# A change to a kernel

A Trainium2 kernel in raw Bass. Each change is traced through the code before it is run; then its result is given, and at the end why.

## The inputs

From the reference program:

~~~python
kernel_name = 'mk_xattn_ffn_d1_seqx_r2_b9cb98'
~~~

The reference program's inputs, by name, type and shape:

~~~text
x: float32 [16, 512, 512]
ctx_1024: float32 [16, 120, 512]
L0_xattn_Wq: float32 [512, 512]
L0_xattn_Wk: float32 [512, 512]
L0_xattn_Wv: float32 [512, 512]
L0_xattn_Wo: float32 [512, 512]
L0_ffn_w_gate: float32 [1536, 512]
L0_ffn_w_up: float32 [1536, 512]
L0_ffn_w_down: float32 [512, 1536]
~~~

## The kernel

This version passes the check below. Parts that the changes do not touch are left out, as marked.

~~~python
import numpy as np
import concourse.bass as bass
from concourse import mybir
from contextlib import ExitStack
FP32 = mybir.dt.float32
FP16 = mybir.dt.float16
I16 = mybir.dt.int16
I32 = mybir.dt.int32
ALU = mybir.AluOpType
ACT = mybir.ActivationFunctionType
AX = mybir.AxisListType
B, S, D, NH, SK, F = 16, 512, 512, 16, 120, 1536
NO = F // 128
NU = 4 * B
NC = 3 * B
QMAX = 32767.0
QS = 4.0
MS = 64.0
SM_SCALE = 1.0 / (float(np.sqrt(32.0)) * QS * QS)
TOP = 16384.0
# ... lines 21 to 27 stand in the diff
NW, ND, NJ = 36, 12, 36
NCONST = 8
def kv_at(s):
    first = sum(n for t, n in KV_STEPS.items() if t < s)
    return range(first, first + KV_STEPS.get(s, 0))
def rotations():
    out = []
    for s in range(-1, NU):
        if s >= 0:
            out.append(("q", s))
        out += [("k", i) for i in kv_at(s) if i % 8 < 4]
    return out
ROTS = rotations()
# ... lines 41 to 49 stand in the diff
    with stack:
        def sem(name):
            return stack.enter_context(nc.semaphore(name))
        def sems(name, n):
            return [sem(f"{name}{i}") for i in range(n)]
        def sbuf(st, name, shape, dt=FP32):
            return st.enter_context(nc.sbuf_tensor(name, shape, dt))
        def sbufs(st, name, n, shape, dt=FP32):
            return [sbuf(st, f"{name}{i}", shape, dt) for i in range(n)]
        PB = stack.enter_context(nc.psum_tensor("banks", [128, 8, 512], FP32))
        bank = [PB[:, i, :] for i in range(8)]
        BQ_, BO_, BP_, BS_ = bank[4], bank[5], bank[6], bank[7]
        id32 = sbuf(stack, "id32", [128, 128])
        amx = sbuf(stack, "amx", [128, 64])
        mv2 = sbuf(stack, "mv2", [128, 64, 2])
        rs2 = sbuf(stack, "rs2", [128, 64])
# ... lines 66 to 70 left out
        XC = sbuf(stack, "XC", [128, 2, 4, 512], FP16)
        XD = sbufs(stack, "XD", 2, [128, 2, 4, 512], FP16)
        WT0 = W0[:].rearrange("p (t a k o) -> p t a k o", t=NO, a=2, k=4)
# ... lines 74 to 77 left out
        s_wld = sems("s_wld", 4)
# ... lines 79 to 106 left out
        s_qe = sem("s_qe")
        s_qw = sems("s_qw", 2)
        s_rm1 = sem("s_rm1")
        s_rm2 = sem("s_rm2")
        s_radd = sem("s_radd")
        s_sm = sem("s_sm")
        s_mx = sem("s_mx")
        s_mt = sem("s_mt")
        s_mte = sem("s_mte")
        s_c1 = sem("s_c1")
        s_p = sem("s_p")
        s_pv = sem("s_pv")
        s_sum = sem("s_sum")
        s_a = sem("s_a")
        s_rc = sem("s_rc")
        s_rg = sem("s_rg")
# ... lines 123 to 129 stand in the diff
        s_xr = sems("s_xr", 2)
        s_o = sem("s_o")
        s_x1 = sem("s_x1")
        s_x1d = sems("s_x1d", 2)
        s_st2 = sem("s_st2")
        s_mv2 = sem("s_mv2")
        s_rs2 = sem("s_rs2")
        s_da = sem("s_da")
        s_ld = sems("s_ld", 2)
        s_jld = sems("s_jld", 3)
        s_wv1 = sem("s_wv1")
        s_wv2 = sem("s_wv2")
        s_ds = sem("s_ds")
        s_dap = sem("s_dap")
        s_dun = sem("s_dun")
        s_dt = sem("s_dt")
# ... lines 146 to 150 left out
        s_xl = sems("s_xl", 2)
# ... lines 152 to 155 left out
        s_xb = sems("s_xb", 2)
        s_xo = sems("s_xo", 2)
# ... lines 158 to 161 left out
        s_ob = sems("s_ob", 3)
        s_gr = sem("s_gr")
        s_gl = sems("s_gl", 2)
        s_gq = sem("s_gq")
        s_gqd = sems("s_gqd", 2)
# ... lines 167 to 175 left out
        s_al = sems("s_al2", 3)
        s_bl = sems("s_bl", 3)
# ... lines 178 to 188 left out
        s_dxr = sems("s_dxr", 2)
        s_dy = sem("s_dy")
        s_dyd = sems("s_dyd", 2)
        s_g = sem("s_g")
        s_ga = sem("s_ga")
        st = stack.enter_context(ExitStack())
        WQ = sbuf(st, "WQ", [128, 2, 4, 512], FP16)
        WO = XC
# ... lines 197 to 200 left out
        wpart = (WK, WV, WQ, WO)
# ... lines 202 to 212 left out
        vun = sbuf(st, "vun", [128, 4])
        qsc = sbuf(st, "qsc", [128, 1])
        X, ST = XA[0], XA[1][:].rearrange("p j d -> p (j d)").bitcast(FP16).rearrange("p (a j d) -> p a j d", a=2, j=4)
        XT = [a[:].rearrange("p a j (k t) -> p a j k t", t=128) for a in XD]
        KR = [W0[:, 3840 * g:3840 * g + 3840].bitcast(FP32).rearrange("p (c n) -> p c n", c=4) for g in range(3)]
        KR.append(sbuf(st, "KR3", [128, 4, 4 * SK]))
        V = sbuf(st, "V", [128, B, 512])
        QE, QW = sbufs(st, "QE", 2, [128, 512]), sbufs(st, "QW", 2, [128, 512])
        QR = sbufs(st, "QR", 8, [128, 512])
        MX = sbuf(st, "MX", [128, 4, 4, 32])
        MT = sbuf(st, "MT", [128, 512], FP16)
        P = sbuf(st, "P", [128, 4, 512])
        A = sbuf(st, "A", [128, 6, 512])
        RC = sbuf(st, "RC", [128, 512])
        RG = sbuf(st, "RG", [128, 64])
        RB = sbufs(st, "RB", 2, [128, 512])
        AH = sbufs(st, "AH", 2, [128, 2, 4, 512], FP16)
# ... lines 230 to 236 stand in the diff
        f32 = lambda a: a.rearrange("p a k n -> p (a k n)").bitcast(FP32).rearrange("p (k n) -> p k n", k=4)
        WLD = [A[:, 0:4, :], P[:], f32(XD[1][:]), RX[:]]
        CX = f32(AH[0][:])
        CS = AH[1]
# ... lines 241 to 246 stand in the diff
        w_li = RW[:, 1024:1280].bitcast(I16)
        w_hl = RW[:, 1280:1792].bitcast(FP16).rearrange("p (a n) -> p a n", a=2)
        w_sc = [RW[:, 1792:1858], RW[:, 1858:1924]]
        def w_source(k):
            if k < 24:
                return (w_gate, w_up)[k // 12][(k % 12) * 128:(k % 12 + 1) * 128, :]
            r, c = divmod(k - 24, 3)
            return w_down[r * 128:(r + 1) * 128, c * 512:(c + 1) * 512]
        def w_home(k):
            return wt_d[k // 12, k % 12]
        def x1_rows(b):
            return x[b].rearrange("(p j) d -> p j d", j=4)
        def kv_bank(i):
            return 5 if i >= 29 or i % 2 == 0 else 6
        def kv_empty(e, i):
            if i % 8 < 4:
                e.wait_ge(s_qe, ROT["k", i] + 1)
# ... lines 264 to 277 left out
            if g == 1:
                e.wait_ge(s_wlo, 2)
            if g == 2:
                e.wait_ge(s_v, 4)
            e.dma_start_transpose(CT4[g].rearrange("p a j (k t) -> p (a j k) t", t=128),
                                  CS[:].rearrange("p a j d -> p (a j d)")).then_inc(s_ct, 16)
        def sp_x_load(e, b):
            if b:
                e.wait_ge(s_xlo, 2 * b)
            e.dma_start(X[:], x1_rows(b)).then_inc(s_x, 16)
        def sp_x_turn(e, b):
            e.wait_ge(s_xlo, 2 * b + 2)
            if b == 1:
                e.wait_ge(s_wlo, 3)
            if b >= 2:
# ... lines 293 to 305 stand in the diff
            e.wait_ge(s_cx, 16)
            e.dma_start(WLD[0], wk.rearrange("(k p) e -> p k e", p=128)).then_inc(s_wld[0], 16)
            sp_x_load(e, 0)
            e.wait_ge(s_wld[0], 16)
            e.dma_start(WLD[1], wv.rearrange("(k p) e -> p k e", p=128)).then_inc(s_wld[1], 16)
            for a, t in ((ck, cosk), (sk, sink)):
                e.dma_start(a[:], t).then_inc(s_tab, 16)
            e.dma_start(WLD[2], wq.rearrange("(k p) e -> p k e", p=128)).then_inc(s_wld[2], 16)
            for a, t in ((cq, cosq), (sq, sinq)):
                e.dma_start(a[:], t).then_inc(s_tab, 16)
            sp_ctx_turn(e, 0)
            sp_ctx_load(e, 1)
            sp_swap(e, 0, 4 * SK)
            sp_swap(e, 1, 4 * SK)
            sp_x_turn(e, 0)
            sp_x_load(e, 1)
            sp_ctx_turn(e, 1)
            sp_ctx_load(e, 2)
            sp_swap(e, 2, 4 * SK)
# ... lines 325 to 350 stand in the diff
                    if i % 8 < 4:
                        sp_swap(e, ROT["k", i], 4 * SK)
                if s == 0:
                    sp_ctx_turn(e, 2)
                    sp_ctx_load(e, 3)
                if s == 3:
                    sp_ctx_turn(e, 3)
# ... lines 358 to 366 stand in the diff
                    sp_x_load(e, b + 2)
                for k in range(12):
                    if w_step(k) == s:
                        if k == 0:
                            e.wait_ge(s_v, 16)
                        if k >= 2:
                            e.wait_ge(s_wl, k - 1)
                        e.dma_start(w_ld[k % 2], w_source(k)).then_inc(s_ld[k % 2], 16)
# ... lines 375 to 382 stand in the diff
                                          wt_d[0, t].rearrange("o a i -> o (a i)")).then_inc(s_wt0, 16)
                if s == 64:
                    for i in range(2):
                        if i == 0:
                            e.wait_ge(s_xlo, 2 * B)
                        else:
                            e.wait_ge(s_xt, 16 * B)
                        e.wait_ge(s_x1d[0], 32 * (i + 1))
                        e.wait_ge(s_x1d[1], 32 * (i + 1))
                        e.dma_start(XA[i][:], x1_d[i]).then_inc(s_xl[i], 16)
        def pe_amax(e, n):
            if n == 0:
                e.wait_ge(s_id, 16)
            e.wait_ge(s_am, n + 1)
            e.transpose(PB[0:1, AMAX_BANK[n], 0:128], amc[:, n:n + 1], id32[:]).then_inc(s_at, 1)
# ... lines 398 to 402 left out
        def pe_kv(e, i):
            g, r = divmod(i, 8)
            pk = bank[kv_bank(i)]
# ... lines 406 to 422 left out
        def pe_scores(e, u):
            b, c = divmod(u, 4)
            g0, bb = divmod(b, 4)
            if u + 4 < NU:
                e.wait_ge(s_mx, u + 5)
            else:
                e.wait_ge(s_mx, NU)
                e.wait_ge(s_p, u)
            if c == 0:
                e.wait_ge(s_mte, b + 1)
            if u == 0:
                e.wait_ge(s_sel, 2)
            for g in range(4):
                e.matmul(PB[0:SK, g, :], KR[g0][32 * g:32 * g + 32, c, bb * SK:(bb + 1) * SK], QR[u % 8][32 * g:32 * g + 32, :],
# ... lines 437 to 439 left out
            t.then_inc(s_c1, 1)
        def pe_queries(e, u):
            b, c = divmod(u, 4)
            if u % 4 == 3 and u >= 7:
                e.wait_ge(s_mte, (u - 3) // 4)
            elif u:
                e.wait_ge(s_qe, ROT["q", u - 1] + 1)
# ... lines 447 to 457 left out
        def pe_largest(e, u):
            b, c = divmod(u, 4)
            g0, bb = divmod(b, 4)
            e.wait_ge(s_radd, ROT["q", u] + 1)
            e.wait_ge(s_radd, ROT["k", 8 * g0 + c] + 1)
            if u >= 5:
                e.wait_ge(s_p, u - 4)
            elif u:
                e.wait_ge(s_mx, u)
            if u == 0:
                e.wait_ge(s_cu, 12)
            for j in range(4):
                for g in range(4):
                    t = e.matmul(PB[:, g, j * SK:(j + 1) * SK], QR[u % 8][32 * g:32 * g + 32, j * 128:(j + 1) * 128],
                                 KR[g0][32 * g:32 * g + 32, c, bb * SK:(bb + 1) * SK], start=True, stop=True)
            t.then_inc(s_sm, 1)
        def pe_turn_largest(e, b):
            e.wait_ge(s_qe, ROT["q", min(NU - 1, 4 * b + 6)] + 1)
            e.wait_ge(s_mx, 4 * b + 4)
            for j in range(4):
                t = e.transpose(BQ_[:, j * 128:(j + 1) * 128], MX[:, j, :, :].rearrange("p g r -> p (g r)"), id32[:])
# ... lines 479 to 485 stand in the diff
                e.wait_ge(s_vu, 3)
            if j == 0:
                e.wait_ge(s_alo, 4 * b + 4)
# ... lines 489 to 495 stand in the diff
        def pe_values(e, u):
            b, c = divmod(u, 4)
            e.wait_ge(s_p, u + 1)
            if u:
                e.wait_ge(s_a, u)
            else:
                kv_empty(e, 27)
            if c == 0:
                e.wait_ge(s_ve, b + 1)
            for g in range(4):
                h = 4 * c + g
                t = e.matmul(BP_[32 * g:32 * g + 32, :], V[0:SK, b, h * 32:h * 32 + 32], P[0:SK, g, :], start=True, stop=True)
            t.then_inc(s_pv, 1)
            if c == 0 and b >= 1:
                e.wait_ge(s_rc, b)
# ... lines 511 to 513 left out
        def pe_attention(e):
# ... lines 515 to 529 left out
            for s in range(NSTEP):
                b, c = divmod(s, 4)
                kv = list(kv_at(s))
                amax = {0: 5, 2: 6, 9: 7, 10: 8}.get(s)
                if 0 <= s - 7 < NU:
                    pe_scores(e, s - 7)
                if s < NU:
                    pe_queries(e, s)
                if amax is not None:
                    if amax == 7:
                        kv_empty(e, 31)
                    pe_amax(e, amax)
                for i in kv[:1]:
                    pe_kv(e, i)
                if 0 <= s - 2 < NU:
                    pe_largest(e, s - 2)
                if amax is not None:
                    pe_amax_all(e, amax)
                if c == 2 and 0 <= b - 1 < B:
# ... lines 549 to 556 stand in the diff
            e.wait_ge(s_wsc, 2 * n + 2)
            if n == 3:
                e.wait_ge(s_k, 16)
            e.activation(wpart[n][:, 0, :, :], WLD[n], ACT.Copy, scale=wsc[:, n, 3:4]).then_inc(s_whi, 1)
        def act_ctx(e, g):
            e.wait_ge(s_cu, 4 * g + 2)
            if g == 0:
                e.wait_ge(s_const, NCONST)
            else:
                e.wait_ge(s_ct, 16 * g)
            e.activation(CS[0:SK, 0, :, :], CX[0:SK], ACT.Copy, scale=cun[0:SK, g, 1:2]).then_inc(s_chi, 1)
        def act_rope_in(e, n):
            if n >= 4:
                before = n - 4 if n < 6 else n - 2
                e.wait_ge(s_rm1, before + 1)
                e.wait_ge(s_qw[n % 2], 32 * (before // 2 + 1))
        def act_kv(e, i):
            g, r = divmod(i, 8)
            if r < 4:
                n = ROT["k", i]
# ... lines 577 to 579 left out
                e.activation(qe(n)[:, 0:4 * SK], bank[kv_bank(i)][:, 0:4 * SK], ACT.Copy, scale=cun[:, g, 2:3]).then_inc(s_qe, 1)
            else:
                e.wait_ge(s_v, 4 * g + r - 3)
                e.wait_ge(s_cu, 4 * g + 4)
                e.activation(V[0:SK, 4 * g + r - 4, :], bank[kv_bank(i)][0:SK, :], ACT.Copy, scale=cun[0:SK, g, 3:4]).then_inc(s_ve, 1)
# ... lines 585 to 595 left out
        def act_attention(e):
# ... lines 597 to 608 left out
            for s in range(NSTEP):
                b, c = divmod(s, 4)
                kv = list(kv_at(s))
                u = s - 7
                if 0 <= u < NU:
                    e.wait_ge(s_c1, u + 1)
# ... lines 615 to 619 left out
                if s < NU:
                    n = ROT["q", s]
# ... lines 622 to 630 left out
                for u in normal_at(s):
                    nb, nc_ = divmod(u, 4)
                    e.wait_ge(s_an, u + 1)
                    if nb >= 2:
                        e.wait_ge(s_o, 4 * (nb - 2) + 4)
                    elif u == 0:
                        e.wait_ge(s_v, 16)
                        e.wait_ge(s_ct, 64)
                    e.activation(AH[nb % 2][:, 0, nc_, :], A[:, u % 6, :], ACT.Copy).then_inc(s_ah, 1)
                if c == 2 and 0 <= b - 1 < B:
                    e.wait_ge(s_mt, b)
                    if b >= 2:
                        e.wait_ge(s_c1, 4 * (b - 2) + 4)
                    e.activation(MT[:], BQ_, ACT.Copy, scale=1.0 / MS).then_inc(s_mte, 1)
# ... lines 645 to 654 left out
                for k in range(12):
                    if w_step(k) + 2 == s:
                        e.wait_ge(s_wx, 2 * k + 2)
                        if k >= 1:
                            e.wait_ge(s_ws, 16 * k)
                        e.activation(w_hl[:, 0, :], w_ld[k % 2], ACT.Copy).then_inc(s_wh, 1)
                u = s - 7
                if 0 <= u < NU:
                    e.wait_ge(s_pv, u + 1)
                    if u >= 6:
                        e.wait_ge(s_alo, u - 5)
                    elif u == 0:
                        e.wait_ge(s_wlo, 1)
                    e.activation(A[:, u % 6, :], BP_, ACT.Copy).then_inc(s_a, 1)
                if c == 2 and 0 <= b - 2 < B:
                    e.wait_ge(s_sum, 4 * (b - 2) + 4)
# ... lines 671 to 676 stand in the diff
        def dve_ctx_max(e, g):
            e.wait_ge(s_cx, 16 * (g + 1))
            if g == 0:
                e.wait_ge(s_const, NCONST)
            n = AMAX.index(f"ctx{g}")
            e.tensor_reduce(amc[0:SK, n:n + 1], CX[0:SK], AX.XY, ALU.max, apply_absolute_value=True).then_inc(s_am, 1)
        def dve_ctx_unit(e, g):
            n = AMAX.index(f"ctx{g}")
            e.wait_ge(s_ab, n + 1)
            e.tensor_scalar(cun[:, g, 0:1], PB[:, AMAX_BANK[n], 128:129], 1.0 / TOP, 1e-30, ALU.mult, ALU.max).then_inc(s_cu, 1)
            e.wait_ge(s_cu, 4 * g + 1)
            e.reciprocal(cun[:, g, 1:2], cun[:, g, 0:1]).then_inc(s_cu, 1)
        def dve_ctx_low(e, g):
            e.wait_ge(s_chi, g + 1)
            e.wait_ge(s_cu, 4 * g + 2)
            e.scalar_tensor_tensor(CS[0:SK, 1, :, :].rearrange("p j d -> p (j d)"), CX[0:SK].rearrange("p j d -> p (j d)"),
# ... lines 693 to 713 left out
        def dve_rope_add(e, n):
            what, i = ROTS[n]
            e.wait_ge(s_rm2, n + 1)
            if what == "q":
                e.tensor_tensor(QR[i % 8][:], QR[i % 8][:], QW[n % 2][:], ALU.add).then_inc(s_radd, 1)
            else:
                g, r = divmod(i, 8)
                e.tensor_tensor(KR[g][:, r, :], KR[g][:, r, :], QW[n % 2][:, 0:4 * SK], ALU.add).then_inc(s_radd, 1)
        def dve_x_stats(e, b):
            e.wait_ge(s_x, 16 * (b + 1))
            if b >= 2:
                e.wait_ge(s_lmv, b - 1)
            for j in range(4):
                e.bn_stats(st1[b % 2][:, j, :], X[:, j, :]).then_inc(s_lst, 1)
            e.wait_ge(s_lst, 4 * b + 4)
            if b >= 2:
                e.wait_ge(s_lnb, b - 1)
            for j in range(4):
                t = e.bn_aggr(mv1[b % 2][:, j, :], st1[b % 2][:, j, :])
            t.then_inc(s_lmv, 1)
        def dve_x_shift(e, b):
            q = rs1[b % 2]
            e.wait_ge(s_lrs, 2 * b + 2)
            e.scalar_tensor_tensor(q[:, 4:8], mv1[b % 2][:, :, 0], -1.0, q[:, 0:4], ALU.mult, ALU.mult).then_inc(s_lnb, 1)
        def dve_x_low(e, b):
            for h in range(2):
# ... lines 740 to 745 stand in the diff
        def dve_w_scale(e, k, ld, s_, n, q):
            e.wait_ge(s_, n)
            if k >= 2:
                e.wait_ge(s_wx, 2 * k - 2)
            e.tensor_reduce(q[:, 0:16], v3(ld), AX.X, ALU.max, apply_absolute_value=True).then_inc(s_wv1, 1)
            e.wait_ge(s_wv1, k + 1)
            e.tensor_scalar(q[:, 16:32], q[:, 0:16], 1.0 / 7.0, 1e-12, ALU.mult, ALU.max).then_inc(s_wv2, 1)
            e.wait_ge(s_wv2, 6 * k + 1)
            e.tensor_reduce(q[:, 64:65], q[:, 16:32], AX.X, ALU.max).then_inc(s_wv2, 1)
            e.wait_ge(s_wv2, 6 * k + 2)
            e.tensor_scalar(uns[:, k:k + 1], q[:, 64:65], 1.0 / WTOP, None, ALU.mult).then_inc(s_wv2, 1)
            e.wait_ge(s_wv2, 6 * k + 3)
            e.reciprocal(q[:, 65:66], uns[:, k:k + 1]).then_inc(s_wv2, 1)
            e.wait_ge(s_wv2, 6 * k + 4)
            e.tensor_scalar(q[:, 48:64], q[:, 16:32], q[:, 65:66], None, ALU.mult).then_inc(s_wv2, 1)
            e.reciprocal(q[:, 32:48], q[:, 16:32]).then_inc(s_wv2, 1)
# ... lines 762 to 768 left out
        def dve_attention(e):
# ... lines 770 to 772 left out
            e.tensor_scalar(selM[:], m4[:].unsqueeze(2).to_broadcast([128, 4, SK]), -MS, None, ALU.mult).then_inc(s_sel, 1)
# ... lines 774 to 793 left out
            dve_w_max(e, 2)
            dve_ctx_low(e, 1)
            dve_amax(e, 4)
            dve_w_unit_of(e, 2)
            e.wait_ge(s_wsc, 5)
            e.tensor_scalar(qsc[:], wsc[:, 2, 2:3], 1.0 / XS, None, ALU.mult).then_inc(s_qsc, 1)
            dve_rope_add(e, 0)
            dve_rope_add(e, 1)
            dve_w_low(e, 2)
            dve_rope_add(e, 2)
            dve_ctx_max(e, 2)
            dve_amax(e, 5)
            dve_ctx_unit(e, 2)
            dve_kv_units(e, 2)
            dve_x_stats(e, 1)
# ... lines 809 to 823 stand in the diff
                    dve_rope_add(e, ROT["q", s - 1])
                    for i in kv_at(s - 1):
# ... lines 826 to 848 stand in the diff
                if 0 <= u < NU:
                    mb, mc = divmod(u, 4)
                    e.wait_ge(s_sm, u + 1)
                    if u == 0:
                        e.wait_ge(s_const, NCONST)
                    if mc == 0 and mb:
                        e.wait_ge(s_mt, mb)
                    e.tensor_reduce(MX[:, :, :, mc].rearrange("p j g -> p g j"),
                                    PB[:, 0:4, 0:4 * SK].rearrange("p g (j s) -> p g j s", j=4), AX.X, ALU.max).then_inc(s_mx, 1)
                if s == 0:
                    dve_ctx_low(e, 2)
                if s == 1:
                    dve_ctx_max(e, 3)
                if s == 2:
                    dve_ctx_unit(e, 3)
                    dve_kv_units(e, 3)
# ... lines 865 to 871 left out
                    dve_v_max(e, 3)
                    e.wait_ge(s_vmx, 4)
                    e.tensor_reduce(amc[:, 8:9], vmx[:], AX.X, ALU.max).then_inc(s_am, 1)
                if s == 10:
                    e.wait_ge(s_ab, 9)
                    e.tensor_scalar(vun[:, 0:1], PB[:, AMAX_BANK[8], 128:129], 1.0 / TOP, 1e-30, ALU.mult, ALU.max).then_inc(s_vu, 1)
                    e.wait_ge(s_vu, 1)
                    e.reciprocal(vun[:, 1:2], vun[:, 0:1]).then_inc(s_vu, 1)
                    e.wait_ge(s_wsc, 7)
                    e.tensor_scalar(vun[:, 2:3], vun[:, 0:1], wsc[:, 3, 2:3], None, ALU.mult).then_inc(s_vu, 1)
                    dve_w_low(e, 3)
                if c == 3 and 0 <= b - 2 < B:
                    e.wait_ge(s_rl, 16 * (b - 1))
                    if b == 2:
                        e.wait_ge(s_vu, 2)
# ... lines 887 to 892 stand in the diff
                    dve_x_low(e, b + 1)
                if c == 3 and 2 <= b + 2 < B:
                    dve_x_stats(e, b + 2)
                for k in range(12):
                    if w_step(k) + 1 == s:
                        q = w_sc[k % 2]
                        dve_w_scale(e, k, w_ld[k % 2], s_ld[k % 2], 16 * (k // 2 + 1), q)
                        dve_w_levels(e, k, w_ld[k % 2], w_li, q[:, 32:48], q[:, 48:64])
                if s in (68, 69):
                    dve_normal(e, s - 68)
            e.wait_ge(s_rs2, 2 * B)
            e.tensor_tensor(xmx[:], xmx[:], mv2[:, :, 0], ALU.subtract).then_inc(s_da, 1)
            e.tensor_tensor(xmn[:], mv2[:, :, 0], xmn[:], ALU.subtract).then_inc(s_da, 1)
            e.wait_ge(s_da, 2)
            e.tensor_tensor(xmx[:], xmx[:], xmn[:], ALU.max).then_inc(s_da, 1)
# ... lines 908 to 915 left out
            e.wait_ge(s_x1d[0], 16 * (NU // 2))
            e.wait_ge(s_x1d[1], 16 * (NU // 2))
            e.tensor_scalar(uns[:, 0:12], uns[:, 0:12], gm[:, 0:1], None, ALU.mult).then_inc(s_g, 1)
        def pool_rope_cosine(e, n):
            what, i = ROTS[n]
            if what == "q":
                v, to, cc = (lambda a: a[:]), QR[i % 8][:], cq[:]
            else:
                v = lambda a: a[:, 0:4 * SK].rearrange("p (b s) -> p b s", b=4)
                to = KR[i // 8][:, i % 8, :].rearrange("p (b s) -> p b s", b=4)
                cc = ck[:].unsqueeze(1).to_broadcast([128, 4, SK])
# ... lines 927 to 929 left out
            if what == "q" and i >= 8:
                e.wait_ge(s_c1, i - 7)
            e.tensor_tensor(to, v(qe(n)), cc, ALU.mult).then_inc(s_rm1, 1)
        def pool_rope_sine(e, n):
            what, i = ROTS[n]
            if what == "q":
                v, ss = (lambda a: a[:]), sq[:]
            else:
                v, ss = (lambda a: a[:, 0:4 * SK].rearrange("p (b s) -> p b s", b=4)), sk[:].unsqueeze(1).to_broadcast([128, 4, SK])
            e.wait_ge(s_qw[n % 2], 32 * (n // 2 + 1))
            e.tensor_tensor(v(QW[n % 2]), v(QW[n % 2]), ss, ALU.mult).then_inc(s_rm2, 1)
        def pool_deviation(e, b):
# ... lines 942 to 945 left out
            e.tensor_scalar(q[:, 0:4], mv1[b % 2][:, :, 1], 1e-5, 1.0, ALU.add, ALU.mult).then_inc(s_lrs, 1)
            e.wait_ge(s_lrs, 2 * b + 1)
            e.tensor_tensor(q[:, 0:4], q[:, 0:4], mh[:], ALU.pow).then_inc(s_lrs, 1)
        def pool_attention(e):
# ... lines 950 to 957 left out
            e.wait_ge(s_const, 7)
            e.memset(AH[1][96:128].rearrange("p a j d -> p (a j d)").bitcast(FP32), 0.0).then_inc(s_const, 1)
            e.wait_ge(s_const, NCONST)
            pool_deviation(e, 0)
            pool_rope_cosine(e, 0)
            pool_rope_sine(e, 0)
            pool_rope_cosine(e, 1)
            pool_rope_sine(e, 1)
            pool_rope_cosine(e, 2)
            pool_rope_sine(e, 2)
            pool_deviation(e, 1)
            pool_rope_cosine(e, 3)
            pool_rope_sine(e, 3)
            for s in range(NSTEP):
                b, c = divmod(s, 4)
# ... lines 973 to 992 stand in the diff
                    e.wait_ge(s_rs2, 2 * ob + 1)
                    e.tensor_tensor(q, q, mh[:], ALU.pow).then_inc(s_rs2, 1)
                for k in range(12):
                    if w_step(k) + 2 == s:
                        e.wait_ge(s_wh, k + 1)
                        e.tensor_tensor(w_hl[:, 1, :], w_ld[k % 2], w_hl[:, 0, :], ALU.subtract).then_inc(s_wl, 1)
            e.wait_ge(s_g, 1)
            e.partition_all_reduce(gm[:, 15:16], gm[:, 14:15], 128, bass.bass_isa.ReduceOp.max).then_inc(s_ga, 1)
        def dve_normal(e, i):
            e.wait_ge(s_xl[i % 2], 16 * (i // 2 + 1))
            e.wait_ge(s_rs2, 2 * i + 2)
            for j in range(4):
                e.tensor_scalar(XA[i % 2][:, j, :], XA[i % 2][:, j, :], mv2[:, 4 * i + j, 0:1], rs2[:, 4 * i + j:4 * i + j + 1],
                                ALU.subtract, ALU.mult).then_inc(s_qn, 1)
        st.close()
# ... lines 1008 to 1011 left out
        st = stack.enter_context(ExitStack())
        WT = [WT0, sbuf(st, "WT1", [128, NO, 2, 4, 128], FP16)]
        XI = XD[0][:, 0, :, :].bitcast(I16)
        XB = sbufs(st, "XB", 2, [128, 2, 4, 4, 128], FP16)
        OB = sbufs(st, "OB", 3, [128, 4, 512])
# ... lines 1017 to 1057 left out
        def sp_gate(e):
# ... lines 1059 to 1062 left out
            for i in range(B):
                if i + 1 < B:
                    sp_levels(e, i + 1)
                if i + 2 < B:
                    e.wait_ge(s_qi, i + 1)
                    e.dma_start(XA[i % 2][:], x1_d[i + 2]).then_inc(s_xl[i % 2], 16)
                for m in range(3 * i, 3 * i + 3):
# ... lines 1070 to 1073 left out
                    if 16 <= m < 16 + NO:
# ... lines 1075 to 1080 left out
        def pe_product(e, w, i, ot):
            k = 12 * B * w + NO * i + ot
            pk = bank[k % 8]
            if ot == 0:
                e.wait_ge(s_xb[i % 2], 16 * (8 * w + i // 2 + 1))
                if i == 0:
                    e.wait_ge((s_wt0, s_wt1)[w], 16 * NO)
            if k >= 8:
                e.wait_ge(s_ev, k - 7)
            for kk in range(4):
                for wa, xa in THREE:
                    t = e.matmul(pk[:].rearrange("p (j t) -> p j t", j=4), WT[w][:, ot, wa, kk, :], XB[i % 2][:, xa, :, kk, :],
                                 start=(kk == 0 and wa == 0 and xa == 0), stop=(kk == 3 and wa == 1))
            t.then_inc(s_mm, 1)
        def pe_gate(e):
            for i in range(B):
                for ot in range(NO):
                    pe_product(e, 0, i, ot)
        def act_evict(e, w, i, ot):
            k = 12 * B * w + NO * i + ot
            n, r = divmod(k, 4)
# ... lines 1102 to 1109 left out
            e.activation(OB[n % 3][:, r, :], bank[k % 8][:], ACT.Copy, scale=uns[:, 12 * w + ot:12 * w + ot + 1]).then_inc(s_ev, 1)
        def act_gate(e):
            e.wait_ge(s_g, 4)
            for i in range(B):
                for ot in range(NO):
# ... lines 1115 to 1135 left out
        def dve_job(e, t):
# ... lines 1137 to 1142 left out
            elif k is None:
# ... lines 1144 to 1183 left out
        def pool_gate(e):
# ... lines 1185 to 1191 left out
            for t in range(NJ):
# ... lines 1193 to 1196 left out
                elif m == ND - 1:
# ... lines 1198 to 1217 left out
        def sp_up(e):
# ... lines 1219 to 1221 left out
            for i in range(B):
                for ot in range(NO):
# ... lines 1224 to 1226 left out
                    if ot == 1 and i == 0:
                        e.wait_ge(s_mm, 12 * B)
                        for t in range(NO):
# ... lines 1230 to 1248 left out
        def pe_up(e):
            for i in range(B):
                for ot in range(NO):
# ... lines 1252 to 1266 left out
        def act_up(e):
            for i in range(B):
                for ot in range(NO):
# ... lines 1270 to 1272 left out
                    elif m and ot % 4 == 0 and m + 1 < NC:
# ... lines 1274 to 1283 left out
        def dve_up(e):
            for i in range(B):
                for ot in range(NO):
# ... lines 1287 to 1289 left out
                    elif m and r == 2 and m + 1 < NC:
                        dve_gated(e, m + 1)
                    n = NC + m
                    ob = OB[n % 3]
                    if r == 3 and m < NC - 1:
                        e.wait_ge(s_ev, 4 * n + 4)
                        e.tensor_reduce(amu[:, m:m + 1], flat(ob[:]), AX.X, ALU.max, apply_absolute_value=True).then_inc(s_ur, 1)
                        e.wait_ge(s_pr, m + 1)
                        e.tensor_reduce(amf[:, 4 * m:4 * m + 4], PR[:], AX.X, ALU.max, apply_absolute_value=True).then_inc(s_prm, 1)
                    if m == NC - 1:
                        e.wait_ge(s_ev, 4 * n + r + 1)
                        e.tensor_reduce(amu[:, m + r:m + r + 1], ob[:, r, :], AX.X, ALU.max, apply_absolute_value=True).then_inc(s_ur, 1)
                        e.wait_ge(s_gs, NC)
                        e.wait_ge(s_prm, m)
                        e.tensor_tensor(PR[:, r, :], GS[m % 2][:, r * 512:(r + 1) * 512], ob[:, r, :], ALU.mult).then_inc(s_prd, 1)
# ... lines 1305 to 1336 left out
        st = stack.enter_context(ExitStack())
# ... lines 1338 to 1342 left out
        OH = sbufs(st, "OH", 2, [128, 2, NO, 512], FP16)
# ... lines 1344 to 1357 left out
        def one_sp(e):
            rb, rk = e.alloc_register("rb"), e.alloc_register("rk")
            e.reg_load(rb, mi[0:1, 1:2])
            e.reg_load(rk, mi[0:1, 2:3])
            vb = e.snap(rb, min_val=0, max_val=15)
# ... lines 1363 to 1395 left out
        def looks(e, name, look, sem_, inc_, m, n):
# ... lines 1397 to 1400 left out
            with e.If_ne(r[3], 0):
                if n == 1:
                    look(e, m)
                else:
                    for k in range(4):
                        looks(e, name, look, sem_, inc_, m + k * (n // 4), n // 4)
            with e.Else():
                e.sem_inc(sem_, inc_ * n)
        def choose(e, name, one, look, sem_, inc_):
            with e.If_eq(regs[name][4], 1):
                one(e)
            with e.Else():
# ... lines 1413 to 1415 left out
                for m in range(0, NC, 16):
                    looks(e, name, look, sem_, inc_, m, 16)
        def sp_down(e):
# ... lines 1419 to 1422 left out
            for i in range(B):
                if i >= 2:
                    e.wait_ge(s_dy, 4 * (i - 2) + 4)
                elif i == 1:
                    e.wait_ge(s_lv, 5 * NC)
                e.dma_start(XRd[i % 2][:], x1_d[i]).then_inc(s_dxr[i % 2], 16)
# ... lines 1429 to 1434 left out
        def pe_rows(e, i, j, c):
            k = 4 * i + j
            pk = bank[k % 8]
# ... lines 1438 to 1440 left out
            for a, wa in ((0, 0), (1, 0), (0, 1)):
                for o4 in range(4):
                    ot = 4 * c + o4
                    t = e.matmul(pk[:].rearrange("p (r n) -> p r n", r=4), OH[i % 2][:, a, ot, j * 128:(j + 1) * 128],
                                 WD[:, :, c, wa, o4, :], start=(ot == 0 and a == 0 and wa == 0),
                                 stop=(c == 2 and wa == 1 and o4 == 3))
            if c == 2:
                t.then_inc(s_dmm, 1)
        def pe_down(e):
            e.wait_ge(s_wtd, 16 * NO)
# ... lines 1451 to 1471 left out
        def act_high(e, m):
            i, c = divmod(m, 3)
# ... lines 1474 to 1476 left out
            elif m == 0:
# ... lines 1478 to 1501 left out
        def dve_product(e, m):
            i, c = divmod(m, 3)
# ... lines 1504 to 1514 left out
        def dve_out(e, i, j):
# ... lines 1516 to 1520 left out
            e.scalar_tensor_tensor(Y[i % 2][:, j, :], bank[k % 8][:], gm[:, 11:12], XRd[i % 2][:, j, :], ALU.mult, ALU.add).then_inc(s_dy, 1)
        def dve_down(e):
# ... lines 1523 to 1535 left out
            e.tensor_reduce(ms[:, 0:3], um[:], AX.X, ALU.add).then_inc(s_cand, 1)
# ... lines 1537 to 1544 left out
            e.tensor_reduce(ms[:, 3:6], uc[:, 1, :].rearrange("p (a b) -> p a b", a=3), AX.X, ALU.add).then_inc(s_cand, 1)
# ... lines 1546 to 1578 left out
        def _(e):
# ... lines 1580 to 1584 left out
        def _(e):
# ... lines 1586 to 1590 left out
        def _(e):
# ... lines 1592 to 1596 left out
        def _(e):
# ... lines 1598 to 1602 left out
        def _(e):
# ... lines 1604 to 1624 left out
def kernel(**inputs):
# ... lines 1626 to 1637 left out
    scr = [nc.dram_tensor(n, s, d, kind="Internal").ap() for n, s, d in (
        ("x1_s", (B, 128, 4, 512), FP32), ("g_s", (B, 128, NO * 512), FP32), ("gq_s", (B, 128, NO * 512), I16),
        ("up_s", (B, 128, NO * 512), FP32), ("xt_s", (B, 128, 2, 4, 4, 128), FP16), ("wt_s", (3, NO, 128, 2, 512), FP16),
# ... lines 1641 to 1644 left out
~~~

## The check

Each version is built for the chip and then run in the instruction-level simulator with its race detector on. The run must end, and the outputs must be finite and agree with the reference within bounds. A version can fail by a data race, a semaphore race, a deadlock, NaN or inf, wrong values, a read of memory that it has not written, or a refusal by the build. The simulator fills memory that was never written with NaN and refuses most reads of bytes that still belong to an earlier tile.

## Change 1, to the kernel above

~~~diff
--- before.py
+++ after.py
@@ -21,7 +21,8 @@
 XS = 1024.0
 WTOP = 2340.0
 THREE = ((0, 0), (0, 1), (1, 0))
-NSTEP = NU + 16
+NSTEP = NU + 12
+LATE = NU - 8
 KV_STEPS = {-1: 8, 0: 3, 1: 3, 2: 3, 3: 3, 4: 3, 5: 3, 6: 3, 7: 2, 8: 1}
 AMAX = ("ctx0", "wk", "wv", "ctx1", "wq", "ctx2", "ctx3", "wo", "v")
 AMAX_BANK = (0, 1, 2, 3, 7, 0, 7, 5, 5)
@@ -41,9 +42,21 @@
 ROT = {what: n for n, what in enumerate(ROTS)}
 def normal_at(s):
     b, c = divmod(s - 13, 4)
-    return [4 * b + 2 * c, 4 * b + 2 * c + 1] if 0 <= b < B and c < 2 else []
+    if s == NSTEP - 4:
+        return list(range(NU - 4, NU))
+    return [4 * b + 2 * c, 4 * b + 2 * c + 1] if 0 <= b < B - 1 and c < 2 else []
+def output_at(s):
+    u = s - 15
+    if u < LATE:
+        return [u] if u >= 0 else []
+    u = LATE + 2 * (u - LATE)
+    return [u, u + 1] if u < NU else []
+def deviations_at(s):
+    if s == NSTEP - 1:
+        return [B - 1]
+    return [output_at(s - 2)[-1] // 4] if output_at(s - 2) and (output_at(s - 2)[-1] + 1) % 4 == 0 and s > 15 else []
 def w_step(k):
-    return 15 + 4 * k
+    return 17 + 4 * k
 def build(nc, x, ctxt, wq, wk, wv, wo, w_gate, w_up, w_down, cosq, sinq, cosk, sink, eye, out, scr):
     x1_d, g_d, gq_d, up_d, xt_d, wt_d, sr_d = scr
     stack = ExitStack()
@@ -123,7 +136,7 @@
         s_rl = sem("s_rl")
         s_rr = sem("s_rr")
         s_rd = sem("s_rd")
-        s_rb = sems("s_rb", 2)
+        s_rb = sems("s_rb", 4)
         s_an = sem("s_an")
         s_ah = sem("s_ah")
         s_alo = sem("s_alo")
@@ -230,7 +243,7 @@
         XR, X1 = [RX[:, i, :] for i in range(2)], [RX[:, 2 + i, :] for i in range(2)]
         st1, mv1 = sbufs(st, "st1", 2, [128, 4, 6]), sbufs(st, "mv1", 2, [128, 4, 2])
         rs1 = sbufs(st, "rs1", 2, [128, 8])
-        st2 = sbuf(st, "st2", [128, 4, 6])
+        st2 = sbuf(st, "st2", [128, 2, 4, 6])
         xmx, xmn = sbuf(st, "xmx", [128, 64]), sbuf(st, "xmn", [128, 64])
         def qe(n):
             return (QE[0], QE[1], QR[6], QR[7])[n] if n < 4 else QE[n % 2]
@@ -241,6 +254,13 @@
         c16 = lambda a: a.rearrange("p k n -> p (k n)").bitcast(FP16).rearrange("p (a j d) -> p a j d", a=2, j=4)
         CT4 = [c16(RX[:]), c16(P[:]), c16(RX[:]), AH[0][:]]
         CT = [a.rearrange("p a j (k t) -> p a j k t", t=128) for a in CT4]
+        def rb(u):
+            if u < NU - 4:
+                return RB[u % 2][:], s_rb[u % 2], 16 * (u // 2 + 1)
+            i = u - NU + 4
+            return QR[i][:], s_rb[i], 16 * ((NU - 4) // 2 + 1) if i < 2 else 16
+        def o_bank(u):
+            return bank[4] if u >= LATE and u % 2 == 0 else bank[5]
         bc = lambda a: a.unsqueeze(2).to_broadcast([128, 16, 32])
         v3 = lambda a: a.rearrange("p (b i) -> p b i", i=32)
         w_ld = [RW[:, 0:512], RW[:, 512:1024]]
@@ -293,13 +313,25 @@
                 e.wait_ge(s_q, 4 * (b - 2) + 4)
             e.dma_start_transpose(XD[b % 2][:].rearrange("p a j (k t) -> p (a j k) t", t=128),
                                   ST.rearrange("p a j d -> p (a j d)")).then_inc(s_xt, 16)
-        def sp_recip(e, u):
+        def dma_recip(e, u):
             b, c = divmod(u, 4)
             e.wait_ge(s_rd, 16 * (b + 1))
-            if u >= 2:
+            if u >= NU - 4:
+                e.wait_ge(s_c1, NU - 4)
+            elif u >= 2:
                 e.wait_ge(s_an, u - 1)
+            to, sem_, _ = rb(u)
+            e.dma_start(to, sr_d[1 + b % 2, 4 * c:4 * c + 4, :].unsqueeze(1).to_broadcast([4, 32, 512])).then_inc(sem_, 16)
+        def dma_sums_out(e, b):
+            e.wait_ge(s_rc, b + 1)
             for g in range(4):
-                e.dma_start(RB[u % 2][32 * g:32 * g + 32, :], sr_d[1 + b % 2, 4 * c + g:4 * c + g + 1, :].to_broadcast([32, 512])).then_inc(s_rb[u % 2], 16)
+                e.dma_start(sr_d[0, g:16:4, :], RC[32 * g:32 * g + 4, :]).then_inc(s_rg, 16)
+        def dma_sums_in(e, b):
+            e.wait_ge(s_rg, 64 * (b + 1))
+            e.dma_start(RG[:], sr_d[0].rearrange("r (e f) -> (r e) f", f=64)).then_inc(s_rl, 16)
+        def dma_recip_out(e, b):
+            e.wait_ge(s_rr, 2 * (b + 1))
+            e.dma_start(sr_d[1 + b % 2].rearrange("r (e f) -> (r e) f", f=64), RG[:]).then_inc(s_rd, 16)
         def sp_attention(e):
             e.dma_start(id32[:], eye).then_inc(s_id, 16)
             sp_ctx_load(e, 0)
@@ -325,26 +357,22 @@
             sp_swap(e, 3, 4 * SK)
             for s in range(NSTEP):
                 b, c = divmod(s, 4)
-                if c == 3 and 0 <= b - 2 < B:
-                    e.wait_ge(s_rc, b - 1)
-                    for g in range(4):
-                        e.dma_start(sr_d[0, g:16:4, :], RC[32 * g:32 * g + 4, :]).then_inc(s_rg, 16)
+                if c == 3 and 0 <= b - 2 < B - 1:
+                    dma_sums_out(e, b - 2)
                 for u in normal_at(s + 1):
-                    sp_recip(e, u)
-                u = s - 14
-                if 0 <= u < NU:
+                    if u < NU - 4:
+                        dma_recip(e, u)
+                for u in output_at(s - 1):
+                    e.wait_ge(s_x1, u + 1)
+                    e.dma_start(x1_d[u // 4, :, u % 4, :], X1[u % 2]).then_inc(s_x1d[u % 2], 16)
+                for u in output_at(s + 1):
                     if u >= 2:
                         e.wait_ge(s_x1, u - 1)
                     else:
                         e.wait_ge(s_wlo, 4)
                     e.dma_start(XR[u % 2], x1_rows(u // 4)[:, u % 4, :]).then_inc(s_xr[u % 2], 16)
-                u = s - 16
-                if 0 <= u < NU:
-                    e.wait_ge(s_x1, u + 1)
-                    e.dma_start(x1_d[u // 4, :, u % 4, :], X1[u % 2]).then_inc(s_x1d[u % 2], 16)
-                if c == 3 and 0 <= b - 2 < B:
-                    e.wait_ge(s_rg, 64 * (b - 1))
-                    e.dma_start(RG[:], sr_d[0].rearrange("r (e f) -> (r e) f", f=64)).then_inc(s_rl, 16)
+                if c == 3 and 0 <= b - 2 < B - 1:
+                    dma_sums_in(e, b - 2)
                 if s < NU:
                     sp_swap(e, ROT["q", s], 512)
                 for i in kv_at(s):
@@ -358,9 +386,8 @@
                 if s == 7:
                     e.wait_ge(s_v, 12)
                     e.dma_start(WLD[3], wo.rearrange("(k p) e -> p k e", p=128)).then_inc(s_wld[3], 16)
-                if c == 3 and 0 <= b - 2 < B:
-                    e.wait_ge(s_rr, 2 * (b - 1))
-                    e.dma_start(sr_d[1 + b % 2].rearrange("r (e f) -> (r e) f", f=64), RG[:]).then_inc(s_rd, 16)
+                if c == 3 and 0 <= b - 2 < B - 1:
+                    dma_recip_out(e, b - 2)
                 if c == 1 and 1 <= b + 1 < B:
                     sp_x_turn(e, b + 1)
                 if c == 2 and 2 <= b + 2 < B:
@@ -375,8 +402,8 @@
                     if w_step(k) + 3 == s:
                         e.wait_ge(s_wl, k + 1)
                         e.dma_start(w_home(k), w_hl).then_inc(s_ws, 16)
-                if 62 <= s < 62 + NO:
-                    t = s - 62
+                if 60 <= s < 60 + NO:
+                    t = s - 60
                     e.wait_ge(s_c1, 48)
                     e.wait_ge(s_ws, 16 * (t + 1))
                     e.dma_start_transpose(WT0[:, t, :, :, :].rearrange("p a k o -> p (a k) o"),
@@ -479,7 +506,11 @@
             t.then_inc(s_mt, 1)
         def pe_output(e, u):
             b, j = divmod(u, 4)
-            if u:
+            if u == LATE:
+                e.wait_ge(s_mte, B)
+            elif u > LATE:
+                e.wait_ge(s_x1, u - 1)
+            elif u:
                 e.wait_ge(s_x1, u)
             else:
                 e.wait_ge(s_wlo, 4)
@@ -489,7 +520,7 @@
             n = 0
             for k in range(4):
                 for wa, a in THREE:
-                    t = e.matmul(BO_, AH[b % 2][:, a, k, j * 128:(j + 1) * 128], WO[:, wa, k, :],
+                    t = e.matmul(o_bank(u), AH[b % 2][:, a, k, j * 128:(j + 1) * 128], WO[:, wa, k, :],
                                  start=(n == 0), stop=(n == 11))
                     n += 1
             t.then_inc(s_o, 1)
@@ -549,8 +580,8 @@
                     pe_turn_largest(e, b - 1)
                 for i in kv[1:]:
                     pe_kv(e, i)
-                if 0 <= s - 15 < NU:
-                    pe_output(e, s - 15)
+                for u in output_at(s):
+                    pe_output(e, u)
                 if 0 <= s - 7 < NU:
                     pe_values(e, s - 7)
         def act_split(e, n):
@@ -671,6 +702,12 @@
                     if b >= 3:
                         e.wait_ge(s_rg, 64 * (b - 2))
                     e.activation(RC[:], BS_, ACT.Copy).then_inc(s_rc, 1)
+                    if b - 2 == B - 1:
+                        dma_sums_out(e, B - 1)
+                        dma_sums_in(e, B - 1)
+                        dma_recip_out(e, B - 1)
+                        for u in range(NU - 4, NU):
+                            dma_recip(e, u)
         def dve_amax(e, n):
             e.wait_ge(s_at, n + 1)
             e.tensor_reduce(amr[0:1, n:n + 1], PB[0:1, AMAX_BANK[n], 0:128], AX.X, ALU.max).then_inc(s_ar, 1)
@@ -740,6 +777,11 @@
                 e.wait_ge(s_xhi, 2 * b + h + 1)
                 e.scalar_tensor_tensor(ST[:, 1, 2 * h:2 * h + 2, :], X[:, 2 * h:2 * h + 2, :], XS, ST[:, 0, 2 * h:2 * h + 2, :],
                                        ALU.mult, ALU.subtract).then_inc(s_xlo, 1)
+        def dve_x1_aggregate(e, b):
+            e.wait_ge(s_st2, 12 * b + 10)
+            for i in range(4):
+                t = e.bn_aggr(mv2[:, 4 * b + i, :], st2[:, b % 2, i, :])
+            t.then_inc(s_mv2, 1)
         def dve_v_max(e, g):
             e.wait_ge(s_ve, 4 * g + 4)
             e.tensor_reduce(vmx[0:SK, g:g + 1], V[0:SK, 4 * g:4 * g + 4, :], AX.XY, ALU.max, apply_absolute_value=True).then_inc(s_vmx, 1)
@@ -809,15 +851,13 @@
             dve_rope_add(e, 3)
             for s in range(NSTEP):
                 b, c = divmod(s, 4)
-                u = s - 16
-                if 0 <= u < NU:
-                    ob, j = divmod(u, 4)
+                for u in output_at(s - 1):
                     e.wait_ge(s_o, u + 1)
                     e.wait_ge(s_xr[u % 2], 16 * (u // 2 + 1))
                     if u >= 2:
                         e.wait_ge(s_x1d[u % 2], 16 * (u // 2))
                         e.wait_ge(s_st2, 3 * (u - 2) + 3)
-                    e.scalar_tensor_tensor(X1[u % 2], BO_, vun[:, 2:3], XR[u % 2], ALU.mult, ALU.add).then_inc(s_x1, 1)
+                    e.scalar_tensor_tensor(X1[u % 2], o_bank(u), vun[:, 2:3], XR[u % 2], ALU.mult, ALU.add).then_inc(s_x1, 1)
                 if s == 0:
                     dve_x_shift(e, 1)
                 elif s <= NU:
@@ -826,23 +866,21 @@
                         if i % 8 < 4:
                             dve_rope_add(e, ROT["k", i])
                 for u in normal_at(s):
-                    e.wait_ge(s_rb[u % 2], 64 * (u // 2 + 1))
-                    e.wait_ge(s_a, u + 1)
-                    e.tensor_tensor(A[:, u % 6, :], A[:, u % 6, :], RB[u % 2][:], ALU.mult).then_inc(s_an, 1)
-                u = s - 16
-                if 0 <= u < NU:
+                    if u >= NU - 4:
+                        to, sem_, n = rb(u)
+                        e.wait_ge(sem_, n)
+                        e.wait_ge(s_a, u + 1)
+                        e.tensor_tensor(A[:, u % 6, :], A[:, u % 6, :], to, ALU.mult).then_inc(s_an, 1)
+                for u in output_at(s - 1):
                     ob, j = divmod(u, 4)
                     e.wait_ge(s_x1, u + 1)
-                    if j == 0 and ob:
-                        e.wait_ge(s_mv2, ob)
-                    e.bn_stats(st2[:, j, :], X1[u % 2]).then_inc(s_st2, 1)
+                    if j == 0 and ob >= 2:
+                        e.wait_ge(s_mv2, ob - 1)
+                    e.bn_stats(st2[:, ob % 2, j, :], X1[u % 2]).then_inc(s_st2, 1)
                     e.tensor_reduce(xmx[:, u:u + 1], X1[u % 2], AX.X, ALU.max).then_inc(s_st2, 1)
                     e.tensor_reduce(xmn[:, u:u + 1], X1[u % 2], AX.X, ALU.min).then_inc(s_st2, 1)
-                    if j == 3:
-                        e.wait_ge(s_st2, 3 * u + 1)
-                        for i in range(4):
-                            t = e.bn_aggr(mv2[:, 4 * ob + i, :], st2[:, i, :])
-                        t.then_inc(s_mv2, 1)
+                    if u >= NU - 1:
+                        dve_x1_aggregate(e, ob)
                 if s in (2, 9, 10):
                     dve_amax(e, {2: 6, 9: 7, 10: 8}[s])
                 u = s - 2
@@ -887,6 +925,8 @@
                     e.reciprocal(RG[:], RG[:]).then_inc(s_rr, 1)
                     e.wait_ge(s_rr, 2 * (b - 2) + 1)
                     e.tensor_scalar(RG[:], RG[:], vun[:, 1:2], None, ALU.mult).then_inc(s_rr, 1)
+                if s >= 16 and output_at(s - 2) and (output_at(s - 2)[-1] + 1) % 4 == 0 and output_at(s - 2)[-1] < NU - 1:
+                    dve_x1_aggregate(e, output_at(s - 2)[-1] // 4)
                 if c == 0 and 2 <= b + 1 < B:
                     dve_x_shift(e, b + 1)
                 if c == 1 and 1 <= b + 1 < B:
@@ -973,20 +1013,24 @@
                 if s < NU:
                     pool_rope_cosine(e, ROT["q", s])
                 for u in normal_at(s):
+                    if u < NU - 4:
+                        to, sem_, n = rb(u)
+                        e.wait_ge(sem_, n)
+                        e.wait_ge(s_a, u + 1)
+                        e.tensor_tensor(A[:, u % 6, :], A[:, u % 6, :], to, ALU.mult).then_inc(s_an, 1)
+                if s < NU:
+                    pool_rope_sine(e, ROT["q", s])
+                for u in normal_at(s):
                     nb, nc_ = divmod(u, 4)
                     e.wait_ge(s_ah, u + 1)
                     e.tensor_tensor(AH[nb % 2][:, 1, nc_, :], A[:, u % 6, :], AH[nb % 2][:, 0, nc_, :], ALU.subtract).then_inc(s_alo, 1)
-                if s < NU:
-                    pool_rope_sine(e, ROT["q", s])
                 for i in kv_at(s):
                     if i % 8 < 4:
                         pool_rope_cosine(e, ROT["k", i])
                         pool_rope_sine(e, ROT["k", i])
                 if c == 3 and 2 <= b + 2 < B:
                     pool_deviation(e, b + 2)
-                u = s - 19
-                if c == 3 and 0 <= u < NU:
-                    ob = u // 4
+                for ob in deviations_at(s):
                     q = rs2[:, 4 * ob:4 * ob + 4]
                     e.wait_ge(s_mv2, ob + 1)
                     e.tensor_scalar(q, mv2[:, 4 * ob:4 * ob + 4, 1], 1e-5, 1.0, ALU.add, ALU.mult).then_inc(s_rs2, 1)
~~~

### Trace

1. Hunks, in order.
 - Constants: NSTEP 80 to 76, LATE=56.
 - Schedules: `normal_at`, new `output_at` and `deviations_at`; `w_step` moves from 15+4k to 17+4k.
 - `s_rb` has 4 members; st2 becomes [128,2,4,6].
 - `rb(u)` sends u>=60 to QR[0..3]; `o_bank` uses bank 4 for even u>=56.
 - SP: one broadcast DMA of 16 replaces four totalling 64. The sums helpers stop at block 14. X1 stores come before XR loads. The WT0 transposes start at s=60.
 - PE: new waits and bank in `pe_output`.
 - ACT: issues block 15's sums and reciprocal DMAs.
 - DVE: two x1 per late step, delayed `dve_x1_aggregate`, normalises only u>=60.
 - Pool: normalises u<60, with sine moved between that and the low halves; deviations follow `deviations_at`.

2. Schedules by hand. normal_at: 13:[0,1], 14:[2,3], ..., 69:[56,57], 70:[58,59], 72:[60..63]. output_at: 15:[0], ..., 70:[55], 71:[56,57], 72:[58,59], 73:[60,61], 74:[62,63], 75:[]. All 64 appear once. The s-1 readers reach [62,63] at s=75, the last step, so every store and stat is issued.

3. Are all 16 aggregates and deviations made? Aggregate(k) runs at s=4k+20 for k<=13, 14 at s=74, 15 inside the stats loop at s=75 through `u >= NU - 1`. Deviations: 20,...,72, then 74 for 14, and 75 gives [15]. `s_rs2` reaches 32, as the tail wait needs.

4. Is an st2 half overwritten early? Block 2 starts at s=24 and waits s_mv2>=1, from aggregate(0) at s=20. Block 14 starts at s=72, waits 13; aggregate(12) was at 68. Block 15 starts at s=74, waits 14; aggregate(13) was at 72. Aggregate(14) at s=74 follows stats of 60,61, but they use half 1 and it reads half 0. Its wait, 12*14+10=178, is the bn_stats of u=59. Safe and satisfiable.

5. Broadcast DMA. Source rows 4c..4c+3, each repeated 32 times, give partition 32g+i row 4c+g, the old layout. Destination [128,512] and source [4,32,512] both hold 65536 elements. Repeating a source is allowed; the Trainium skill says only that a destination must name each element once. Whether the builder insists on equal rank is not visible in any printed line, so this is residual doubt.

6. `s_rb` counts. u<60: 16*(u//2+1), one DMA of 16 each. Parity 0 has 30 of these, 480, and u=60 waits 16*31=496. s_rb[2] and [3] wait 16. SP and ACT both increment s_rb[0]; can they mix? ACT at s=70 has waited s_an>=60, which follows Pool's wait on the DMA of u=59, and 58 before it. The increments are ordered.

7. ACT's hand-over for block 15. RG write by `dma_sums_in(15)` against the read in `dma_recip_out(14)`: SP waited s_rd>=240 before recips 56..59, those feed Pool's s_an, and ACT waited s_an 60. sr_d[0], rewritten by sums_out(15), was last read by sums_in(14), whose s_rl fed DVE, then s_rr, then that same chain. sr_d[2] was last read by block 13's broadcasts, consumed before. The same chain puts SP's last waits on s_rd and s_rg before ACT's increments.

8. QR[0..3] as landing places. Their last queries are u=56..59. The wait `s_c1, NU - 4` is the end of scores(59); largest(u) precedes scores(u) on PE, whose matmuls complete in order. QR[4..7] are untouched. That covers every reader.

9. Does ACT at s=70 block for ever? It waits s_rr>=32, from DVE at s=71. Before that DVE needs x1(55): s_o 56 from PE s=70, placed before pe_values(63); XR loaded by SP at s=69; store 53 at SP s=69. It needs s_rl 256, which ACT issues first. A(63) and the AH highs of 58,59 precede the RC block on ACT. Nothing needed by DVE comes later on ACT, so no cycle.

10. Bank 4. Its last old users are the queries to s=63 and the MT transpose read by ACT at s=66; `s_mte, B` covers both for u=56. u=57 waits s_x1>=56, so bank 5 was read by x1(55). u=58 waits 57, u=59 waits 58. Each bank is read before it is rewritten.

11. Late SP and DVE cycle. DVE s=72, x1(57): needs store 55, SP s=71, issued before SP waits s_x1 57 and 58 for XR 58,59. DVE s=73, x1(58): needs store 56, SP s=72, placed before that step's XR loads. This is why stores come first: with loads first, SP would wait s_x1>=59 while x1(58) waits for store 56. X1 reuse also waits s_st2>=3*56+3=171, issued at s=72. It closes.

12. Normals. Pool s=13: cosine(13), then normals 0,1 from SP s=12. SP s=13 issues recip(2), waiting s_an>=1, before swap(13); Pool makes s_an before sine(13), which needs that swap. The order avoids the cycle. Operands are SBUF fp32, legal for Pool. Low halves wait s_ah, which ACT makes after s_an.

13. s_an from two engines: DVE's 61..64 follow the ACT DMAs issued after s_an>=60. AH[1] for block 15 waits s_o>=56, made at PE s=70. A slots: u=63 needs s_alo>=58, made at s=69. PE output(60) at s=73 waits s_alo 64 from Pool s=72, with DVE normals fed by step 9. No blockage.

14. Weights. Loads at 17+4k, DVE 18+4k, ACT and Pool 19+4k, stores 20+4k; the last store is s=64. Transpose t at 60+t needs store t at 20+4t: t=11 gives 71 against 64. KR[0..2] in W0 are free at s_c1 48, since blocks 0..11 are scored.

15. Phase end. Gate product k=4,5 rewrites banks 4,5 after s_xb; the left-out lines produce XB, apparently from levels that need the maximum over all x1, hence after x1(63). New tenants of QR's bytes also follow left-out waits. st2 grows 96 bytes; the total cannot be formed.

16. Weighing. No fault emerged in counts, ordering or cycles. The riskiest new access is ACT's RG and sr_d traffic for block 15, closed by its `s_an` wait at s=70. Doubt remains over the DMA shape and hidden reuse after `st.close()`. The forecast is that it passes.

Verdict before the run: it passes the check (chance of passing: 77 in 100).

### Result

The version passed the check. It also gave the right result on a Trainium2 chip.

## Why change 1 passed

A near version deadlocked:

~~~text
DeadlockException: Deadlock detected!
simulate(): machine quiescent with 55 timeline(s) still parked — deadlock:
  core 0 I-11660: parked on SemWait { wait: SyncWait { sync_type: semaphore, id: 170, ant_name: Some("s_mv2"), wait_mode: sem_ge_imm, wait_value: Some(1), wait_reg: None }, receive_overhead_ns: 35 }
  core 0 I-14049: parked on SemWait { wait: SyncWait { sync_type: semaphore, id: 143, ant_name: Some("s_mx"), wait_mode: sem_ge_imm, wait_value: Some(19), wait_reg: None }, receive_overhead_ns: 29 }
~~~

From that version to this one:

~~~diff
--- before.py
+++ after.py
@@ -244,5 +244,5 @@
         st1, mv1 = sbufs(st, "st1", 2, [128, 4, 6]), sbufs(st, "mv1", 2, [128, 4, 2])
         rs1 = sbufs(st, "rs1", 2, [128, 8])
-        st2 = sbuf(st, "st2", [128, 4, 6])
+        st2 = sbuf(st, "st2", [128, 2, 4, 6])
         xmx, xmn = sbuf(st, "xmx", [128, 64]), sbuf(st, "xmn", [128, 64])
         def qe(n):
@@ -781,5 +781,5 @@
             e.wait_ge(s_st2, 12 * b + 10)
             for i in range(4):
-                t = e.bn_aggr(mv2[:, 4 * b + i, :], st2[:, i, :])
+                t = e.bn_aggr(mv2[:, 4 * b + i, :], st2[:, b % 2, i, :])
             t.then_inc(s_mv2, 1)
         def dve_v_max(e, g):
@@ -875,7 +875,7 @@
                     ob, j = divmod(u, 4)
                     e.wait_ge(s_x1, u + 1)
-                    if j == 0 and ob:
-                        e.wait_ge(s_mv2, ob)
-                    e.bn_stats(st2[:, j, :], X1[u % 2]).then_inc(s_st2, 1)
+                    if j == 0 and ob >= 2:
+                        e.wait_ge(s_mv2, ob - 1)
+                    e.bn_stats(st2[:, ob % 2, j, :], X1[u % 2]).then_inc(s_st2, 1)
                     e.tensor_reduce(xmx[:, u:u + 1], X1[u % 2], AX.X, ALU.max).then_inc(s_st2, 1)
                     e.tensor_reduce(xmn[:, u:u + 1], X1[u % 2], AX.X, ALU.min).then_inc(s_st2, 1)
~~~

The easiest place to break was the order on DVE's own queue. The change moves the `bn_aggr` work out of the stats loop: `dve_x1_aggregate` for block 0 is issued at s=20, late in the step. At s=20 the stats loop also handles u=4, the first row of block 1, and it comes earlier in the queue.

With a single `st2`, the near version ran `if j == 0 and ob: e.wait_ge(s_mv2, ob)`. DVE therefore waited for `s_mv2` >= 1 ahead of the only instruction that could raise it. That is the message's `s_mv2`, value 1. The other park, `s_mx` >= 19, is likely `pe_scores` for u=14 at s=21. Its increment comes from DVE's reduction for u=18, which stands behind the blocked wait.

Here `st2[:, ob % 2, j, :]` gives adjacent blocks separate halves, and the wait is `if j == 0 and ob >= 2` with value `ob - 1`. Block 1 needs no wait. Block 2, at s=24, waits for 1, already issued at s=20. Late on, block 15 at s=74 waits for 14, and aggregate 13 was issued at s=72.

Before the change, the inline aggregate at `j == 3` preceded the next block's stats, so one buffer sufficed. The rule, from the code and the message, is that an in-order queue cannot wait for its own later instruction.

The trace in hindsight. The forecast was right. Step 4 decided it: it recounted the half-buffer waits at s=24, 72 and 74, although it did not trace block 1 at s=20, where the near version stopped. Step 16 ranked the `RG` and `sr_d` traffic as riskiest, while the near run broke at `st2`. The pass settles step 5's doubt about the builder accepting the [4, 32, 512] source for a [128, 512] destination. Step 15 rested on left-out lines for the phase end and for the tenants after `st.close()`; the passing run reported no fault there.

To carry over. When a consumer is moved later on an in-order queue, find the first instruction that reuses its buffer and check that its wait can be met by something issued earlier; if not, issue the consumer before that reuse, or add a second buffer with a wait count lowered by one.
